# A change to a kernel

A Trainium2 kernel in raw Bass. Each change is traced through the code before it is run; then its result is given, and at the end why.

## The inputs

From the reference program:

~~~python
kernel_name = 'mk_flamingo_gated_d1_seqx_r4_6d0349'
~~~

The reference program's inputs, by name, type and shape:

~~~text
x: float32 [4, 512, 256]
ctx_1024: float32 [4, 1024, 256]
g_xattn: float32 [1]
g_ffn: float32 [1]
L0_xattn_Wq: float32 [256, 256]
L0_xattn_bq: float32 [256]
L0_xattn_Wk: float32 [256, 256]
L0_xattn_bk: float32 [256]
L0_xattn_Wv: float32 [256, 256]
L0_xattn_bv: float32 [256]
L0_xattn_Wo: float32 [256, 256]
L0_xattn_bo: float32 [256]
L0_ffn_gate_w: float32 [256, 8]
L0_ffn_gate_b: float32 [8]
L0_ffn_sw1: float32 [1, 256, 512]
L0_ffn_sb1: float32 [1, 512]
L0_ffn_sw2: float32 [1, 256, 256]
L0_ffn_sb2: float32 [1, 256]
L0_ffn_rw1: float32 [8, 256, 512]
L0_ffn_rb1: float32 [8, 512]
L0_ffn_rw2: float32 [8, 256, 256]
L0_ffn_rb2: float32 [8, 256]
~~~

## The kernel

This version passes the check below. Parts that the changes do not touch are left out, as marked.

~~~python
import math
from contextlib import ExitStack
import concourse.bass as bass
from concourse import mybir
F32 = mybir.dt.float32
F32R = mybir.dt.float32r
BF16 = mybir.dt.bfloat16
ALU = mybir.AluOpType
ACT = mybir.ActivationFunctionType
X_AXIS = mybir.AxisListType.X
P = 128
NB, NQ, NK, D = 4, 512, 1024, 256
NH, DH = 16, 16
DT = D // P
QT = NQ // P
KT = NK // P
HG = 4
NG = NH // HG
UNITS = NB * NG
TERMS = ((0, 0), (0, 1), (1, 0), (1, 1), (0, 2), (2, 0))
SROWS = len(TERMS) * DH
MROWS = SROWS + 3
VW = 32
NE = 9
NR = NE - 1
FF = 256
EARLY = 3
WCOLS = DT * 2 * FF + DT * D
BLK = 512
EPS = 1e-5
SCALE = 1.0 / DH ** 0.5
def build(nc, x, ctx_in, gates, wqkv, bqkv, wo, bo, gate_w, gate_b, wexp, b1, b2, ident, tri, out):
    dram = lambda name, shape, dt: nc.dram_tensor(name, shape, dt, kind="Internal").ap()
# ... lines 34 to 38 left out
    with ExitStack() as es:
        sb = lambda name, shape, dt=F32, st=es: st.enter_context(nc.sbuf_tensor(name, shape, dt))
        ps = lambda name, shape, st=es: st.enter_context(nc.psum_tensor(name, shape, F32))
        sem = lambda name: es.enter_context(nc.semaphore(name))
        xs = sb("xs", [P, NB * QT, D])
        idn = sb("idn", [P, P])
        eW1H = sb("eW1H", [P, EARLY, DT, 2 * FF], F32R)
        eW1L = sb("eW1L", [P, EARLY, DT, 2 * FF], F32R)
        eW2H = sb("eW2H", [P, EARLY, DT, D], F32R)
        eW2L = sb("eW2L", [P, EARLY, DT, D], F32R)
        wraw = sb("wraw", [P, 2, WCOLS])
        trimask = sb("trimask", [P, NR, NR])
        tg_in = sb("tg_in", [P, 2])
        tg = sb("tg", [P, 2])
        bq_s = sb("bq_s", [P, 3, DT])
        gb_s = sb("gb_s", [NR, 1])
        gw_raw = sb("gw_raw", [P, DT, NR])
        gwH = sb("gwH", [P, DT, NR], F32R)
        gwL = sb("gwL", [P, DT, NR], F32R)
        blank = sb("blank", [P, 1])
        none = sb("none", [HG * QT, 1])
        stats = sb("stats", [P, QT, 6])
        mv = sb("mv", [P, QT, 2])
        veps = sb("veps", [P, QT])
        std = sb("std", [P, QT])
        rstd = sb("rstd", [P, QT])
        nt = sb("nt", [P, QT])
        sa = ExitStack()
        a_names = [("parts", [P, 3, DT, 3, BLK], BF16), ("vst", [P, 4, 2, NH, VW], F32), ("kf", [P, 2, BLK], F32),
                   ("wA_raw", [P, 3, DT, D], F32), ("ctxt", [P, 2, QT, D], F32), ("zA", [P, QT, D], F32),
                   ("wAH", [P, 3, DT, D], F32R), ("wAL", [P, 3, DT, D], F32R), ("tH", [P, 3, DT, BLK], F32R),
                   ("tL", [P, 3, DT, BLK], F32R)]
        parts, vst, kf, wA_raw, ctxt, zA, wAH, wAL, tH, tL = (sb(*a, sa) for a in a_names)
        sa.close()
        nbytes = lambda shape, dt: (2 if dt == BF16 else 4) * math.prod(shape[1:])
        z_names = [("zTH", [P, 2, DT, BLK], F32R), ("zTL", [P, 2, DT, BLK], F32R), ("a_in", [P, QT, D], F32),
                   ("aT", [P, DT, BLK], F32), ("wo_s", [P, DT, D], F32), ("bo_s", [P, D], F32),
                   ("z2", [P, QT, D], F32), ("pt", [P, 4, QT, NR], F32), ("small", [P, 3, QT], F32),
                   ("cmp", [P, 2, QT * NR, NR], F32), ("rank", [P, QT * NR], F32), ("cwT", [NE, 2, BLK], F32),
                   ("b1_s", [P, NE, 4], F32), ("b2_s", [NE, D], F32)]
        zTH, zTL, a_in, aT, wo_s, bo_s, z2, pt, small, cmp, rank, cwT, b1_s, b2_s = (sb(*a) for a in z_names)
        lT = cmp[0:NR].rearrange("e a r n -> e (a r n)")
        sB = ExitStack()
        b_names = [("pr", [P, 4, HG, NQ], F32), ("vt", [P, NG, KT, HG * VW], F32), ("osb", [P, NQ], F32),
                   ("rden", [P, QT * HG], F32), ("ast", [P, 2, QT, HG * DH], F32)]
        pr, vt, osb, rden, ast = (sb(*b, sB) for b in b_names)
        over = sum(nbytes(a, t) for _, a, t in a_names) - sum(nbytes(a, t) for _, a, t in z_names + b_names)
        if over > -64:
            sb("gap", [P, over // 4 + 32], F32, sB)
        mneg = sb("mneg", [P, 2, HG * QT], F32, sB)
# ... lines 89 to 96 left out
        lW2L = sb("lW2L", [P, NE - EARLY, DT, D], F32R)
        cwb = sb("cwb", [P, 2, BLK])
        sil = sb("sil", [P, 2, BLK])
        g = sb("g", [P, 2, BLK])
        gH = sb("gH", [P, 2, 2, BLK], F32R)
        gL = sb("gL", [P, 2, 2, BLK], F32R)
        yT = aT
        o_s = z2
        pa = ExitStack()
        psT = ps("psT", [P, DT, BLK], pa)
        psF = ps("psF", [P, DT, BLK], pa)
        psV = ps("psV", [P, 2, 2, D], pa)
        pa.close()
# ... lines 110 to 113 left out
        pb.close()
        psX = ps("psX", [P, 2, BLK])
        psH = ps("psH", [P, 2, 2, BLK])
        psY = ps("psY", [P, 2, BLK])
        psE = psO[:].rearrange("p a t -> p (a t)")
        consts = sem("consts"); idn_in = sem("idn_in")
        wkv_in = sem("wkv_in"); wq_in = sem("wq_in")
        x0_in = sem("x0_in"); x_in = sem("x_in")
        ctx_ld = [sem("ctx_in0"), sem("ctx_in1")]
        c_in = sem("c_in"); v_ld = [sem(f"unit_v_in{s}") for s in range(NG)]
        wA_hi = sem("wA_hi"); wA_ok = sem("wA_ok")
        gw_ok = sem("gw_ok")
        dchain = sem("dve_chain")
        tanh_ok = sem("tanh_ok")
        var_ok = sem("var_ok"); std_ok = sem("std_ok"); z_ok = sem("z_ok")
        t_full = sem("t_full"); t_hi = sem("t_hi"); t_split = sem("t_split")
        f_full = sem("f_full"); f_taken = sem("f_taken"); r_ok = sem("r_ok"); k_ok = sem("k_parts_ok")
        v_full = sem("v_full"); v_taken = sem("v_taken")
        qk_st = [sem(f"parts_stored{c}") for c in range(3)]
        v_st = [sem(f"v_stored{s}") for s in range(4)]
        pads = sem("pads"); ones_k = sem("ones_k"); cw_ones = sem("cw_ones")
        unit_ld = [sem(f"unit_in{s}") for s in range(NG)]
        m_ld = [sem(f"max_in{s}") for s in range(NG)]
        m_full = sem("m_full"); m_free = sem("m_free")
        mt_full = sem("mt_full"); mt_copied = sem("mt_copied"); mt_split = sem("mt_split"); m_chain = sem("m_chain"); none_ok = sem("none_ok")
        s_full = sem("s_full"); e_done = sem("exp_done")
        pv_done = sem("pv_done")
        o_copied = sem("o_copied"); ot_full = sem("ot_full"); o_taken = sem("o_taken")
# ... lines 142 to 155 left out
        def w1(e, part):
            return (eW1H, eW1L)[part][:, e] if e < EARLY else (lW1H, lW1L)[part][:, e - EARLY]
        def w2(e, part):
            return (eW2H, eW2L)[part][:, e] if e < EARLY else (lW2H, lW2L)[part][:, e - EARLY]
        def cw_of(b):
            return cwT[:, bass.ds(b % 2, 1)].rearrange("e a t -> e (a t)")
        TILES = HG * QT
        FIRST = 12
        REST = TILES - FIRST
        AHEAD = TILES + FIRST
        MAX_TURN = 2
        MAX_COPY = 3
        LEAD = 2
        EARLY_PLACES = [(NB - 2, 1, place) for place in ("v1", "v3", "f0", "f1")]
        EARLY_PLACES += [(NB - 2, 2, place) for place in ("f0", "f1")]
        EARLY_PLACES += [(NB - 1, c, place) for c in range(2) for place in ("v1", "v2", "v3", "f0", "f1")]
        def early_tiles(b, c, place):
            if not isinstance(b, int):
                return []
            return [i for i, where in enumerate(EARLY_PLACES) if where == (b, c, place)]
        def max_tiles(u, step):
            for j in (2 * step, 2 * step + 1):
                yield (j, 1, FIRST + j) if j < REST else (j, 2, j - REST)
        def exists(last, u):
            return not last or u < NG
        block = es.enter_context(nc.Block())
        @block.sync
        def _(sp):
            sp.dma_start(ctxt[:, 0], ctx_in[0, 0:BLK].rearrange("(t p) d -> p t d", p=P)).then_inc(ctx_ld[0], 16)
            sp.dma_start(idn[:], ident).then_inc(idn_in, 16)
            sp.dma_start(wA_raw[:, 1:3], wqkv[:, 1:3]).then_inc(wkv_in, 16)
            sp.dma_start(ctxt[:, 1], ctx_in[0, BLK:2 * BLK].rearrange("(t p) d -> p t d", p=P)).then_inc(ctx_ld[1], 16)
            sp.dma_start(wA_raw[:, 0], wqkv[:, 0]).then_inc(wq_in, 16)
            sp.dma_start(xs[:, 0:QT, :], x[0].rearrange("(t p) d -> p t d", p=P)).then_inc(x0_in, 16)
            sp.dma_start(tg_in[:], gates).then_inc(consts, 16)
            sp.dma_start(bq_s[:], bqkv).then_inc(consts, 16)
            sp.dma_start(gw_raw[:], gate_w).then_inc(consts, 16)
            sp.dma_start(gb_s[:], gate_b).then_inc(consts, 16)
            sp.dma_start(trimask[:], tri).then_inc(consts, 16)
            for b in range(1, NB):
                sp.dma_start(xs[:, b * QT:(b + 1) * QT, :],
                             x[b].rearrange("(t p) d -> p t d", p=P)).then_inc(x_in, 16)
            def stores(b, load_next, before_last=None):
                if load_next:
                    for h in range(2):
                        sp.wait_ge(t_full, 6 * b + 2 * h + 2)
                        sp.dma_start(ctxt[:, h], ctx_in[b + 1, h * BLK:(h + 1) * BLK].rearrange(
                            "(t p) d -> p t d", p=P)).then_inc(ctx_ld[h], 16)
                for c in range(3):
                    if c == 2 and before_last:
                        before_last()
                    if c < 2:
                        for s in range(2):
                            slot = 2 * c + s
                            sp.wait_ge(v_taken, 2 + 4 * b + slot + 1)
                            sp.dma_start(v_pad[b, 2 * slot:2 * slot + 2].rearrange("t p c -> p t c"),
                                         vst[:, slot].rearrange("p t h v -> p t (h v)")).then_inc(v_st[slot], 16)
                    for m in range(DT):
                        sp.wait_ge(k_ok, 2 + 6 * b + 2 * c + m + 1)
                        dst = q_parts[b] if c == 2 else k_parts[b, :, :, c * BLK:(c + 1) * BLK]
                        sp.dma_start(dst[:, m * P:(m + 1) * P, :].rearrange("s p t -> p s t"),
                                     parts[:, c, m]).then_inc(qk_st[c], 16)
            def load_unit(b, u):
                for t, (qp, kp) in enumerate(TERMS):
                    rows = slice(t * DH, (t + 1) * DH)
                    heads = slice(u * HG * DH, (u + 1) * HG * DH)
                    sp.dma_start(qst[rows, u], q_parts[b, qp, heads, :].rearrange("(h d) t -> d h t", d=DH)
                                 ).then_inc(unit_ld[u], 16)
                    sp.dma_start(kst[rows, u], k_parts[b, kp, heads, :].rearrange("(h d) t -> d h t", d=DH)
                                 ).then_inc(unit_ld[u], 16)
            def load_values(b, u):
                sp.dma_start(vt[:, u], v_pad[b, :, :, u * HG * VW:(u + 1) * HG * VW].rearrange("k p c -> p k c")
                             ).then_inc(v_ld[u], 16)
            def load_max(b, u):
                for s in range(3):
                    sp.dma_start(qst[SROWS + s:SROWS + s + 1, u], msb[:, u % 2, s, :]).then_inc(m_ld[u], 16)
            def first_unit():
                for c in range(3):
                    sp.wait_ge(qk_st[c], 32 + 32)
                load_unit(0, 0)
# ... lines 236 to 240 left out
            def first_max():
                sp.wait_ge(mt_split, 1)
                load_max(0, 0)
            stores(NB - 1, False)
            first_max()
            sp.wait_ge(f_full, 6 + 6 * NB)
            for s in range(4):
                sp.wait_ge(v_st[s], 16 + 16)
# ... lines 249 to 258 left out
            def unit_dmas(b, u, last):
                if exists(last, u + 1):
                    sp.wait_ge(mt_split, 4 * b + u + 2)
                    load_max(b, (u + 1) % NG)
                if not last:
                    sp.wait_ge(pv_done, 4 + KT * (4 * b + u + 1))
                    load_unit(b + 1, u)
                    load_values(b + 1, u)
                sp.wait_ge(o_taken, 4 * b + u + 2)
                sp.dma_start(attn[b, :, :, u * HG * DH:(u + 1) * HG * DH], ast[:, u % 2]).then_inc(a_st[u % 2], 16)
# ... lines 269 to 282 left out
            def store_weights(b):
                sp.wait_ge(cwt_ok, b + 1)
                cols = bass.ds(b * BLK, BLK)
                sp.dma_start(cw_rows[:, cols], cw_of(b)[0:NR]).then_inc(cw_st, 16)
            def broadcast_weights(b, e):
                sp.wait_ge(g_ok, 2 + 18 * b + (2 * (e - 1) if e > 2 else 0))
                row = cw_rows[e - 1:e, bass.ds(b * BLK, BLK)]
                sp.dma_start(cwb[:, e % 2, :], row.to_broadcast([P, BLK])).then_inc(cwb_ld[e % 2], 16)
            def expert_dmas(b, last):
                for e in range(3, NE):
                    broadcast_weights(b, e)
                if not last:
                    sp.wait_ge(at_full, b + 2)
                    sp.dma_start(a_in[:], attn[(b + 2) % NB]).then_inc(a_ld, 16)
                    store_weights(b + 1)
                    sp.wait_ge(cw_st, 16 * (b + 2))
                    for e in (1, 2):
                        broadcast_weights(b + 1, e)
                sp.wait_ge(y_taken, b + 2)
                sp.dma_start(out[b].rearrange("(t p) d -> p t d", p=P), o_s[:]).then_inc(out_st, 16)
            sp.wait_ge(at_full, 1)
            sp.dma_start(a_in[:], attn[1]).then_inc(a_ld, 16)
            store_weights(0)
            sp.wait_ge(ot_full, UNITS)
            sp.wait_ge(cw_st, 16)
            for e in (1, 2):
                broadcast_weights(0, e)
            with sp.Fori(0, NB - 1) as b:
                expert_dmas(b, False)
            expert_dmas(NB - 1, True)
            sp.wait_ge(out_st, 16 + 16 * NB)
            sp.wait_ge(a_ld, 16 * (NB + 1))
        @block.gpsimd
        def _(pool):
            for s, n in ((f_full, 6), (t_split, 2), (f_taken, 2), (k_ok, 2), (v_taken, 2), (m_free, 2), (e_done, 2),
                         (pv_done, 4), (o_taken, 1), (g_ok, 2), (w2_done, 2), (y_taken, 1), (out_st, 16)):
                pool.sem_inc(s, n)
            for c in range(3):
                pool.sem_inc(qk_st[c], 32)
            for s in range(4):
                pool.sem_inc(v_st[s], 16)
            for s in range(2):
                pool.sem_inc(a_st[s], 16)
            nc.gpsimd.memset(none[:], 0.0).then_inc(none_ok, 1)
            pool.wait_ge(none_ok, 1)
            nc.gpsimd.memset(vst[:, :, :, :, DH:VW].rearrange("p a b h v -> p (a b h) v"), 0.0).then_inc(pool_c, 1)
            pool.wait_ge(pool_c, 1)
            nc.gpsimd.memset(vst[:, :, :, :, DH:DH + 1].rearrange("p a b h v -> p (a b h) v"), 1.0).then_inc(pads, 1)
            pool.wait_ge(pads, 1)
            nc.gpsimd.memset(kst[SROWS:MROWS], 1.0).then_inc(ones_k, 1)
            pool.wait_ge(ones_k, 1)
            def split_max(n, parity):
                pool.wait_ge(mt_copied, n + 1)
                nc.gpsimd.tensor_tensor(msb[:, parity, 0], mcp[:], none[:].to_broadcast([HG * QT, P]), ALU.subtract).then_inc(m_chain, 1)
                pool.wait_ge(m_chain, 3 * n + 1)
                nc.gpsimd.tensor_tensor(mcp[:], mcp[:], msb[:, parity, 0], ALU.subtract).then_inc(m_chain, 1)
                pool.wait_ge(m_chain, 3 * n + 2)
                nc.gpsimd.tensor_tensor(msb[:, parity, 1], mcp[:], none[:].to_broadcast([HG * QT, P]), ALU.subtract).then_inc(m_chain, 1)
                pool.wait_ge(m_chain, 3 * n + 3)
                nc.gpsimd.tensor_tensor(msb[:, parity, 2], mcp[:], msb[:, parity, 1], ALU.subtract
                                        ).then_inc(mt_split, 1)
            def third_parts(b):
                for c in range(3):
                    for m in range(DT):
                        pool.wait_ge(r_ok, 6 * b + 2 * c + m + 1)
                        nc.gpsimd.tensor_tensor(parts[:, c, m, 2], kf[:, m], parts[:, c, m, 1],
                                                ALU.subtract).then_inc(k_ok, 1)
            pool.wait_ge(z_ok, 1)
            nc.gpsimd.dma_start(wraw[:, 0], wexp[0]).then_inc(raw_ld[0], 16)
            nc.gpsimd.dma_start(wraw[:, 1], wexp[1]).then_inc(raw_ld[1], 16)
# ... lines 353 to 357 left out
            for s in range(4):
                pool.wait_ge(v_st[s], 16 + 16 * NB)
            pool.wait_ge(f_full, 6 + 6 * NB)
            nc.gpsimd.memset(cwT[:], 1.0).then_inc(cw_ones, 1)
            pool.wait_ge(cw_ones, 1)
            def prepare(e, r, outs):
                nw1 = DT * 2 * FF
                base = 1 + 3 * e
                hi1, lo1, hi2, lo2 = outs
                raw1, raw2 = wraw[:, r, 0:nw1], wraw[:, r, nw1:WCOLS]
                nc.gpsimd.tensor_copy(hi1, raw1).then_inc(pool_c, 1)
                pool.wait_ge(pool_c, base + 1)
                nc.gpsimd.tensor_tensor(lo1, raw1, hi1.bitcast(F32), ALU.subtract).then_inc(pool_c, 1)
                nc.gpsimd.tensor_copy(hi2, raw2).then_inc(pool_c, 1)
                pool.wait_ge(pool_c, base + 3)
                nc.gpsimd.tensor_tensor(lo2, raw2, hi2.bitcast(F32), ALU.subtract).then_inc(w_ok, 1)
                pool.wait_ge(w_ok, e + 1)
            def flat(tensors, e):
                return tuple(t[:, bass.ds(e, 1)].rearrange("p a k c -> p (a k c)") for t in tensors)
# ... lines 377 to 389 left out
            for s in range(2):
                pool.wait_ge(a_st[s], 16 + 16 * UNITS // 2)
            for e in range(EARLY, NE):
                r = e % 2
                pool.wait_ge(raw_ld[r], 16 * (e // 2 + 1))
                prepare(e, r, flat((lW1H, lW1L, lW2H, lW2L), e - EARLY))
                if e + 2 < NE:
                    nc.gpsimd.dma_start(wraw[:, r], wexp[e + 2]).then_inc(raw_ld[r], 16)
        @block.scalar
        def _(act):
            def sqrt_of(n):
                act.wait_ge(var_ok, n)
                nc.scalar.activation(std[:], veps[:], ACT.Sqrt).then_inc(std_ok, 1)
            def weights_high(part):
                nc.scalar.copy(wAH[:, part].rearrange("p a k c -> p (a k c)"),
                               wA_raw[:, part].rearrange("p a k c -> p (a k c)")).then_inc(wA_hi, 1)
            act.wait_ge(wkv_in, 16)
            weights_high(slice(1, 3))
            def high(b, c):
                act.wait_ge(f_full, 6 * b + 2 * c + 2)
                for k in range(DT):
                    act.wait_ge(t_full, 6 * b + 2 * c + k + 1)
                    nc.scalar.copy(tH[:, c, k], psT[:, k]).then_inc(t_hi, 1)
            def biased(b, c):
                for m in range(DT):
                    i = 6 * b + 2 * c + m
                    act.wait_ge(f_full, 6 + i + 1)
                    act.wait_ge(k_ok, i + 1)
                    act.wait_ge(qk_st[c], 32 * (b + 1))
                    bias = bq_s[:, 0 if c == 2 else 1, m:m + 1]
                    nc.scalar.activation(kf[:, m], psF[:, m], ACT.Identity, bias=bias)
                    nc.scalar.activation(parts[:, c, m, 0], psF[:, m], ACT.Identity,
                                         bias=bias).then_inc(f_taken, 1)
            def values(b, c):
                for s in range(2):
                    slot = 2 * c + s
                    act.wait_ge(v_full, 4 * b + slot + 1)
                    act.wait_ge(v_st[slot], 16 * (b + 1))
                    nc.scalar.copy(vst[:, slot, :, :, 0:DH], psV[:, s].rearrange("p t (h d) -> p t h d", d=DH)
                                   ).then_inc(v_taken, 1)
            def phase_a(b, last):
                values(b, 0)
                biased(b, 0)
                high(b, 2)
                if not last:
                    sqrt_of(b + 2)
                values(b, 1)
                biased(b, 1)
                if not last:
                    high(b + 1, 0)
                biased(b, 2)
                if not last:
                    high(b + 1, 1)
            def copy_max(n, parity):
                act.wait_ge(mt_full, n + 1)
                nc.scalar.copy(mcp[:], psO[0:TILES, parity, 0:P]).then_inc(mt_copied, 1)
            high(0, 0)
            high(0, 1)
# ... lines 448 to 458 left out
            def exponentials(s, slot, j):
                if j == 0:
                    act.wait_ge(pv_done, s + 1)
                act.wait_ge(s_full, 4 * s + j + 1)
                nc.scalar.activation(pr[:, slot, j], psS[:, j % 2], ACT.Exp, scale=SCALE).then_inc(e_done, 1)
            for s in range(LEAD):
                for j in range(HG):
                    exponentials(s, s % 4, j)
            def unit_exps(b, u, last):
                n = 4 * b + u
                for k in range(KT):
                    ahead = exists(last, u + (k + LEAD) // KT)
                    for j in range(HG):
# ... lines 472 to 476 left out
                        if k == KT - 1 and j == 1:
                            act.wait_ge(pv_done, 4 + KT * (n + 1))
                            nc.scalar.copy(osb[:], psO[:, u % 2]).then_inc(o_copied, 1)
                    if last and u == NG - 1 and k in router and k < KT - 1:
                        router[k](0)
            def r_attn(b):
                act.wait_ge(at_full, b + 1)
                for k in range(DT):
                    nc.scalar.activation(aT[:, k], psX[:, k], ACT.Identity,
                                         bias=bq_s[:, 2, k:k + 1]).then_inc(at_ok, 1)
            def r_sqrt(b):
                sqrt_of(NB + 1 + b)
            def r_high(b):
                act.wait_ge(zt_full, b + 1)
                for k in range(DT):
                    nc.scalar.copy(zTH[:, bass.ds(b % 2, 1), k].rearrange("p a c -> p (a c)"), psX[:, k]).then_inc(zt_hi, 1)
            def r_logits(b):
                act.wait_ge(lg_full, b + 1)
                nc.scalar.activation(lT[:], psX[0:NR, 0], ACT.Identity, bias=gb_s[:, 0:1]).then_inc(lg_sb, 1)
            def r_exp(b):
                act.wait_ge(d_ok, b + 1)
                nc.scalar.activation(pt[:, 1], pt[:, 0], ACT.Exp).then_inc(ex_ok, 1)
            def r_cwt(b):
                act.wait_ge(cwt_full, b + 1)
                nc.scalar.copy(cw_of(b)[0:NR], psX[0:NR, 0]).then_inc(cwt_ok, 1)
            router = {0: r_attn, 2: r_sqrt, 3: r_high, 4: r_logits, 5: r_exp, 7: r_cwt}
            with act.Fori(0, NB - 1) as b:
# ... lines 504 to 510 left out
            def silu(b, e, j):
                act.wait_ge(h_full, 18 * b + 2 * e + j + 1)
                nc.scalar.activation(sil[:, j], psH[:, j, 0], ACT.Silu, bias=b1_s[:, e, j:j + 1]).then_inc(sil_ok, 1)
            def gated_high(b, e, j):
                if j == 0:
                    act.wait_ge(w2_done, 9 * b + (e + 1 if e else 2))
                act.wait_ge(g_ok, 2 + 18 * b + 2 * e + j + 1)
                nc.scalar.copy(gH[:, e % 2, j], g[:, j]).then_inc(gh_ok, 1)
            def sum_copy(b):
                act.wait_ge(w2_done, 2 + 9 * (b + 1))
                for m in range(DT):
                    nc.scalar.copy(yT[:, m], psY[:, m]).then_inc(y_copied, 1)
            for s in range(2):
                act.wait_ge(a_st[s], 16 + 16 * UNITS // 2)
# ... lines 525 to 529 left out
            def experts(b, last):
                for e in range(1, NE):
                    for j in range(2):
                        silu(b, e, j)
                        gated_high(b, e, j)
                    if not last and e - 1 in router:
                        router[e - 1](b + 1)
                if not last:
                    silu(b + 1, 0, 0)
                sum_copy(b)
                if not last:
                    gated_high(b + 1, 0, 0)
                    silu(b + 1, 0, 1)
# ... lines 543 to 547 left out
        def _(dve):
            V = nc.vector
            def chain(ins, value):
                ins.then_inc(dchain, 1)
                dve.wait_ge(dchain, value)
            NORM1, NORM2 = 3, 7
            def variances(rows, base):
                V.memset(blank[:], 0.0)
                for t in range(QT):
                    last = V.bn_stats(stats[:, t], rows(t))
                chain(last, base + 1)
                V.memset(blank[:], 0.0)
                for t in range(QT):
                    last = V.bn_aggr(mv[:, t], stats[:, t])
                chain(last, base + 2)
                V.tensor_scalar(veps[:], mv[:, :, 1], EPS, None, ALU.add).then_inc(var_ok, 1)
            def normalise(rows, dst, done, nth, base):
                dve.wait_ge(std_ok, nth)
                chain(V.reciprocal(rstd[:], std[:]), base + 1)
                chain(V.tensor_tensor(nt[:], rstd[:], rstd[:], ALU.mult), base + 2)
                chain(V.tensor_tensor(nt[:], nt[:], veps[:], ALU.mult), base + 3)
                chain(V.tensor_scalar(nt[:], nt[:], -0.5, 1.5, ALU.mult, ALU.add), base + 4)
                chain(V.tensor_tensor(rstd[:], rstd[:], nt[:], ALU.mult), base + 5)
                for t in range(QT):
                    last = V.tensor_scalar(dst[:, t], rows(t), mv[:, t, 0:1], rstd[:, t:t + 1],
                                           ALU.subtract, ALU.mult)
                last.then_inc(done, 1)
            def x_rows(b):
                return lambda t: xs[:, bass.ds(b * QT + t, 1)].rearrange("p a d -> p (a d)")
            def low(b, c):
                for k in range(DT):
                    dve.wait_ge(t_hi, 6 * b + 2 * c + k + 1)
                    V.tensor_tensor(tL[:, c, k], psT[:, k], tH[:, c, k].bitcast(F32),
                                    ALU.subtract).then_inc(t_split, 1)
            def early_tile(i):
                dve.wait_ge(m_full, i + 1)
                V.tensor_reduce(mneg[:, 0, i:i + 1], psE, X_AXIS, ALU.max, negate=True).then_inc(m_free, 1)
            def early(b, c, place):
                for i in early_tiles(b, c, place):
                    early_tile(i)
            def second_parts(b, c, base):
                for t in range(QT):
                    early(b, c, f"v{t}")
                for m in range(DT):
                    early(b, c, f"f{m}")
                    dve.wait_ge(f_taken, 2 + 6 * b + 2 * c + m + 1)
                    chain(V.tensor_tensor(kf[:, m], kf[:, m], parts[:, c, m, 0], ALU.subtract), base + m + 1)
                    V.tensor_copy(parts[:, c, m, 1], kf[:, m]).then_inc(r_ok, 1)
            def weights_low(nth, part):
                dve.wait_ge(wA_hi, nth)
                V.tensor_tensor(wAL[:, part].rearrange("p a k c -> p (a k c)"),
                                wA_raw[:, part].rearrange("p a k c -> p (a k c)"),
                                wAH[:, part].bitcast(F32).rearrange("p a k c -> p (a k c)"),
                                ALU.subtract).then_inc(wA_ok, 1)
# ... lines 602 to 606 left out
            variances(x_rows(0), 0)
            normalise(x_rows(0), zA, z_ok, 1, 2)
            A_LINKS = 2 + 5 + 6
            def phase_a(b, last):
                base = b * A_LINKS + 7
                second_parts(b, 0, base)
                low(b, 2)
                if not last:
                    dve.wait_ge(x_in, 16 * (NB - 1))
                    variances(x_rows(b + 1), base + 2)
                    second_parts(b, 1, base + 4)
                    low(b + 1, 0)
                    normalise(x_rows(b + 1), zA, z_ok, b + 2, base + 6)
                    second_parts(b, 2, base + 11)
                    low(b + 1, 1)
                else:
                    second_parts(b, 1, base + 2)
                    second_parts(b, 2, base + 4)
# ... lines 625 to 633 left out
            def reduce_tile(t, parity, i):
                dve.wait_ge(m_full, t + 1)
                V.tensor_reduce(mneg[:, parity, i:i + 1], psM[:, i % 2], X_AXIS, ALU.max,
                                negate=True).then_inc(m_free, 1)
            for i in range(FIRST):
                reduce_tile(TILES + i, 1, i)
            B1 = B0
            U_LINKS = 1
            def unit(b, u, last):
# ... lines 643 to 653 left out
                o = psO[:, u % 2].rearrange("p (h v) -> p h v", v=VW)
                used = U_LINKS if exists(last, u + 1) else RL + 1
                chain(V.reciprocal(rden[:], o[:, :, DH]), links + used)
                dve.wait_ge(a_st[u % 2], 16 * (2 * b + u // 2 + 1))
                V.tensor_tensor(ast[:, u % 2].rearrange("p t (h d) -> p (t h) d", d=DH), o[:, :, 0:DH],
                                rden[:].unsqueeze(2).to_broadcast([P, QT * HG, DH]), ALU.mult).then_inc(o_taken, 1)
            def r_residual(b, base):
                if not isinstance(b, int):
                    dve.wait_ge(out_st, 16 * b)
                dve.wait_ge(wo_full, b + 1)
                V.tensor_tensor(z2[:], psX[:].rearrange("p a (t d) -> p (a t) d", d=D),
                                bo_s[:].unsqueeze(1).to_broadcast([P, QT, D]), ALU.add).then_inc(dchain, 1)
                dve.wait_ge(dchain, base + 1)
                rows = xs[:, bass.ds(b * QT, QT)]
                chain(V.scalar_tensor_tensor(out=rows, in0=z2[:], scalar=tg[:, 0:1], in1=rows, op0=ALU.mult,
                                             op1=ALU.add), base + 2)
                variances(x_rows(b), base + 2)
            def r_norm(b, base):
                normalise(x_rows(b), z2, z2_ok, NB + 1 + b, base)
            def r_low(b, base):
                for k in range(DT):
                    dve.wait_ge(zt_hi, 2 * b + k + 1)
                    V.tensor_tensor(zTL[:, bass.ds(b % 2, 1), k].rearrange("p a c -> p (a c)"), psX[:, k],
                                    zTH[:, bass.ds(b % 2, 1), k].bitcast(F32).rearrange("p a c -> p (a c)"),
                                    ALU.subtract).then_inc(zt_ok, 1)
            def r_shift(b, base):
                dve.wait_ge(lt_full, b + 1)
                lg = psX[:, 1, 0:QT * NR].rearrange("p (t e) -> p t e", e=NR)
                chain(V.tensor_reduce(small[:, 0], lg, X_AXIS, ALU.max, negate=True), base + 1)
                V.tensor_tensor(pt[:, 0], lg, small[:, 0].unsqueeze(2).to_broadcast([P, QT, NR]),
                                ALU.add).then_inc(d_ok, 1)
# ... lines 685 to 707 left out
            RL = 17
# ... lines 709 to 718 left out
            E_LINKS = 2 * NR + RL
            def gate(b, e, j, value):
                dve.wait_ge(sil_ok, 18 * b + 2 * e + j + 1)
                if e:
                    if j == 0:
                        dve.wait_ge(cwb_ld[e % 2], 16 * (4 * b + (e + 1) // 2))
                    chain(V.tensor_tensor(sil[:, j], sil[:, j], cwb[:, e % 2], ALU.mult), value)
                elif not isinstance(b, int):
                    dve.wait_ge(gl_ok, 18 * b - 1 + j)
                V.scalar_tensor_tensor(out=g[:, j], in0=psH[:, j, 1], scalar=b1_s[:, e, 2 + j:3 + j],
                                       in1=sil[:, j], op0=ALU.add, op1=ALU.mult).then_inc(g_ok, 1)
            def gated_low(b, e, j):
                dve.wait_ge(gh_ok, 18 * b + 2 * e + j + 1)
                V.tensor_tensor(gL[:, e % 2, j], g[:, j], gH[:, e % 2, j].bitcast(F32),
                                ALU.subtract).then_inc(gl_ok, 1)
# ... lines 734 to 738 left out
            def experts(b, last):
                links = C1 + E_LINKS * b
                count = 0
                for e in range(1, NE):
# ... lines 743 to 747 left out
                    gated_low(b, e, 0)
                    if not last and e - 1 in router:
                        f, before = router[e - 1]
                        f(b + 1, links + count)
                        count += {1: 4, 2: 5, 3: 0, 5: 1, 6: 7}[e - 1]
                gated_low(b, NE - 1, 1)
                if not last:
                    gate(b + 1, 0, 0, 0)
                    gate(b + 1, 0, 1, 0)
                    gated_low(b + 1, 0, 0)
                dve.wait_ge(yt_full, b + 1)
                if last:
                    dve.wait_ge(out_st, 16 * (b + 1))
                V.scalar_tensor_tensor(out=o_s[:], in0=psY[:].rearrange("p a (t d) -> p (a t) d", d=D),
                                       scalar=tg[:, 1:2], in1=xs[:, bass.ds(b * QT, QT)], op0=ALU.mult,
                                       op1=ALU.add).then_inc(y_taken, 1)
            with dve.Fori(0, NB - 1) as b:
                experts(b, False)
            experts(NB - 1, True)
        @block.tensor
        def _(pe):
            mm, tr = nc.tensor.matmul, nc.tensor.transpose
            pe.wait_ge(idn_in, 16)
            def turn(b, c):
                src = zA if c == 2 else ctxt[:, c]
                if c == 2:
                    pe.wait_ge(z_ok, b + 1)
                else:
                    pe.wait_ge(ctx_ld[c], 16 * (b + 1))
                for k in range(DT):
                    pe.wait_ge(t_split, 6 * b + 2 * c + k + 1)
                    for t in range(QT):
                        last = tr(psT[:, k, t * P:(t + 1) * P], src[:, t, k * P:(k + 1) * P], idn[:])
                    last.then_inc(t_full, 1)
            def turn_max(n, parity, tiles, first=False):
                pe.wait_ge(m_free, 2 + tiles)
                if not first:
                    pe.wait_ge(o_taken, n)
                tr(psO[0:TILES, parity, 0:P], mneg[:, parity], idn[:]).then_inc(mt_full, 1)
            def early(b, c, place):
                for i in early_tiles(b, c, place):
                    if i == 0:
                        pe.wait_ge(unit_ld[0], 16 * 12)
                    else:
                        pe.wait_ge(m_free, 2 + i)
                    h, qt = divmod(i, QT)
                    for half in range(2):
                        last = mm(psE[:, half * BLK:(half + 1) * BLK],
                                  qst[0:SROWS, 0, h, qt * P:(qt + 1) * P],
                                  kst[0:SROWS, 0, h, half * BLK:(half + 1) * BLK], start=True, stop=True)
                    last.then_inc(m_full, 1)
            def project(b, c):
                pe.wait_ge(t_split, 2 + 6 * b + 2 * c + 2)
                terms = ((wAH, tH), (wAL, tH), (wAH, tL))
                if c < 2:
                    for t in range(QT):
                        if t % 2 == 0:
                            pe.wait_ge(v_taken, 4 * b + 2 * c + t // 2 + 1)
                        for i, (wt, tt) in enumerate(terms):
                            for k in range(DT):
                                last = mm(psV[:, t // 2, t % 2], tt[:, c, k, t * P:(t + 1) * P], wt[:, 2, k],
                                          start=(i == 0 and k == 0), stop=(i == 2 and k == DT - 1))
                        if t % 2:
                            last.then_inc(v_full, 1)
                        early(b, c, f"v{t}")
                w = 0 if c == 2 else 1
                if c == 2:
                    pe.wait_ge(wA_ok, 2)
                for m in range(DT):
                    pe.wait_ge(f_taken, 6 * b + 2 * c + m + 1)
                    for i, (wt, tt) in enumerate(terms):
                        for k in range(DT):
                            last = mm(psF[:, m], wt[:, w, k, m * P:(m + 1) * P], tt[:, c, k],
                                      start=(i == 0 and k == 0), stop=(i == 2 and k == DT - 1))
                    last.then_inc(f_full, 1)
                    early(b, c, f"f{m}")
                    if m == 0 and c == 2 and isinstance(b, int) and b == NB - 1:
                        turn_max(0, 0, TILES, first=True)
            def phase_a(b, last):
                project(b, 0)
                turn(b, 2)
                project(b, 1)
                if not last:
                    turn(b + 1, 0)
                project(b, 2)
                if not last:
                    turn(b + 1, 1)
            turn(0, 0)
            turn(0, 1)
            pe.wait_ge(wA_ok, 1)
            with pe.Fori(0, NB - 2) as b:
                phase_a(b, False)
            phase_a(NB - 2, False)
            phase_a(NB - 1, True)
            def max_tile(t, slot, i):
                h, qt = divmod(i, QT)
                pe.wait_ge(m_free, t + 1)
                for half in range(2):
                    last = mm(psM[:, i % 2, half * BLK:(half + 1) * BLK],
                              qst[0:SROWS, slot, h, qt * P:(qt + 1) * P],
                              kst[0:SROWS, slot, h, half * BLK:(half + 1) * BLK], start=True, stop=True)
                last.then_inc(m_full, 1)
            def score_tile(s, slot, kt, j):
                pe.wait_ge(e_done, 4 * s + j + 1)
                mm(psS[:, j % 2], kst[:, slot, j, kt * P:(kt + 1) * P], qst[:, slot, j], start=True,
                   stop=True).then_inc(s_full, 1)
            pe.wait_ge(f_taken, 2 + 6 * NB)
            pe.wait_ge(v_taken, 2 + 4 * NB)
            pe.wait_ge(ones_k, 1)
            pe.wait_ge(unit_ld[1], 16 * 12)
            BEFORE = 5
# ... lines 859 to 866 left out
            def values(b, u, k):
                n = 4 * b + u
                if k == 0:
                    pe.wait_ge(mt_copied, n + 1)
                    pe.wait_ge(v_ld[u], 16 * (b + 1))
                pe.wait_ge(e_done, 2 + 4 * (8 * n + k + 1))
                for j in range(HG):
                    last = mm(psO[j * VW:(j + 1) * VW, u % 2], vt[:, u, k, j * VW:(j + 1) * VW], pr[:, k % 4, j],
                              start=(k == 0), stop=(k == KT - 1), skip_group_check=True)
                last.then_inc(pv_done, 1)
            def unit(b, u, last):
# ... lines 878 to 885 left out
                    def score(j):
                        if ahead:
                            score_tile(8 * n + k + LEAD, slot, kt, j)
# ... lines 889 to 902 left out
                for t in range(QT):
                    fin = tr(psO[:, u % 2, t * P:(t + 1) * P], osb[:, t * P:(t + 1) * P], idn[:])
                fin.then_inc(ot_full, 1)
            def r_attn(b):
                pe.wait_ge(a_ld, 16 * (b + 1))
                if not isinstance(b, int):
                    pe.wait_ge(cwt_ok, b)
                for k in range(DT):
                    for t in range(QT):
                        last = tr(psX[:, k, t * P:(t + 1) * P], a_in[:, t, k * P:(k + 1) * P], idn[:])
                last.then_inc(at_full, 1)
            def r_wo(b):
                pe.wait_ge(at_ok, 2 * b + 2)
                for t in range(QT):
                    for k in range(DT):
                        last = mm(psX[:, t // 2, (t % 2) * D:(t % 2 + 1) * D], aT[:, k, t * P:(t + 1) * P], wo_s[:, k],
                                  start=(k == 0), stop=(k == DT - 1))
                last.then_inc(wo_full, 1)
            def r_turn(b):
                pe.wait_ge(z2_ok, b + 1)
                for k in range(DT):
                    for t in range(QT):
                        last = tr(psX[:, k, t * P:(t + 1) * P], z2[:, t, k * P:(k + 1) * P], idn[:])
                last.then_inc(zt_full, 1)
            def zt(part, b, k):
                return (zTH, zTL)[part][:, bass.ds(b % 2, 1), k].rearrange("p a c -> p (a c)")
            def r_logits(b):
                pe.wait_ge(zt_ok, 2 * b + 2)
                for i, (wt, part) in enumerate(((gwH, 0), (gwL, 0), (gwH, 1))):
                    for k in range(DT):
                        last = mm(psX[0:NR, 0], wt[:, k], zt(part, b, k), start=(i == 0 and k == 0),
                                  stop=(i == 2 and k == DT - 1))
                last.then_inc(lg_full, 1)
            def r_lturn(b):
                pe.wait_ge(lg_sb, b + 1)
                for t in range(QT):
                    last = mm(psX[:, 1, t * NR:(t + 1) * NR], lT[:, t * P:(t + 1) * P], idn[0:NR, 0:NR],
                              start=True, stop=True)
                last.then_inc(lt_full, 1)
            def r_cturn(b):
                pe.wait_ge(cw_ok, b + 1)
                for t in range(QT):
                    last = tr(psX[0:NR, 0, t * P:(t + 1) * P], pt[:, 3, t], idn[:])
                last.then_inc(cwt_full, 1)
            router = {0: r_attn, 1: r_wo, 3: r_turn, 4: r_logits, 5: r_lturn, 7: r_cturn}
# ... lines 948 to 951 left out
            for u in range(NG):
                if u == NG - 1:
                    pe.wait_ge(c_in, 16 * 4)
                    pe.wait_ge(gw_ok, 1)
                    pe.wait_ge(m_free, 2 + UNITS * TILES)
                unit(NB - 1, u, True)
            def second(b, e, k, stop=False):
                pe.wait_ge(gl_ok, 18 * b + 2 * e + k + 1)
                if e == 0 and k == 0:
                    pe.wait_ge(y_taken, b + 1)
                for m in range(DT):
                    for i, (part, gt) in enumerate(((0, gH), (1, gH), (0, gL))):
                        last = mm(psY[:, m], w2(e, part)[:, k, m * P:(m + 1) * P], gt[:, e % 2, k],
                                  start=(e == 0 and k == 0 and i == 0), stop=(stop and i == 2))
                if k:
                    last.then_inc(w2_done, 1)
            def first(b, e, j):
                pe.wait_ge(g_ok, 18 * b + 2 * e + j + 1)
                for ab in range(2):
                    m = 2 * ab + j
                    for i, (wp, zp) in enumerate(((0, 0), (1, 0), (0, 1))):
                        for k in range(DT):
                            last = mm(psH[:, j, ab], w1(e, wp)[:, k, m * P:(m + 1) * P], zt(zp, b, k),
                                      start=(i == 0 and k == 0), stop=(i == 2 and k == DT - 1))
                last.then_inc(h_full, 1)
            def turn_sum(b):
                pe.wait_ge(y_copied, 2 * b + 2)
                for t in range(QT):
                    for m in range(DT):
                        last = tr(psY[:, t // 2, (t % 2) * D + m * P:(t % 2) * D + (m + 1) * P],
                                  yT[:, m, t * P:(t + 1) * P], idn[:])
                last.then_inc(yt_full, 1)
            def experts(b, last):
                for e in range(1, NE):
# ... lines 986 to 989 left out
                    second(b, e - 1, 1)
                    if not last and e - 1 in router:
                        router[e - 1](b + 1)
                if not last:
                    pe.wait_ge(zt_ok, 2 * b + 4)
                    first(b + 1, 0, 0)
# ... lines 996 to 999 left out
                second(b, NE - 1, 1, stop=True)
                if not last:
                    first(b + 1, 0, 1)
                turn_sum(b)
# ... lines 1004 to 1007 left out
            first(0, 0, 1)
            pe.wait_ge(o_taken, UNITS + 1)
            with pe.Fori(0, NB - 1) as b:
                experts(b, False)
            experts(NB - 1, True)
def kernel(x, ctx_1024, g_xattn, g_ffn, L0_xattn_Wq, L0_xattn_bq, L0_xattn_Wk, L0_xattn_bk, L0_xattn_Wv,
           L0_xattn_bv, L0_xattn_Wo, L0_xattn_bo, L0_ffn_gate_w, L0_ffn_gate_b, L0_ffn_sw1, L0_ffn_sb1,
           L0_ffn_sw2, L0_ffn_sb2, L0_ffn_rw1, L0_ffn_rb1, L0_ffn_rw2, L0_ffn_rb2):
    import numpy as np
    import concourse.bacc as bacc
    from concourse.bass_utils import run_bass_kernel_spmd
    def rows(w):
        w = np.asarray(w)
        return w.reshape(w.shape[0] // P, P, w.shape[1]).transpose(1, 0, 2)
    def spread(v, n=P):
        return np.broadcast_to(np.asarray(v), (n, np.asarray(v).shape[0]))
    w1 = np.concatenate([np.asarray(L0_ffn_sw1), np.asarray(L0_ffn_rw1)])
    w2 = np.concatenate([np.asarray(L0_ffn_sw2), np.asarray(L0_ffn_rw2)])
    b1 = np.concatenate([np.asarray(L0_ffn_sb1), np.asarray(L0_ffn_rb1)])
    arrays = {
        "x": x, "ctx": ctx_1024,
        "gates": spread(np.concatenate([np.asarray(g_xattn), np.asarray(g_ffn)])),
        "wqkv": np.stack([rows(np.asarray(w).T) for w in (L0_xattn_Wq, L0_xattn_Wk, L0_xattn_Wv)], axis=1),
        "bqkv": np.stack([np.asarray(v).reshape(DT, P).T for v in (L0_xattn_bq, L0_xattn_bk, L0_xattn_bv)], axis=1),
        "wo": rows(np.asarray(L0_xattn_Wo).T), "bo": spread(L0_xattn_bo),
        "gate_w": rows(L0_ffn_gate_w), "gate_b": np.asarray(L0_ffn_gate_b).reshape(NR, 1),
        "wexp": np.stack([np.concatenate([rows(a).reshape(P, -1), rows(c).reshape(P, -1)], axis=1)
                          for a, c in zip(w1, w2)]),
        "b1": b1.reshape(NE, 4, P).transpose(2, 0, 1),
        "b2": np.concatenate([np.asarray(L0_ffn_rb2), np.asarray(L0_ffn_sb2)]),
        "ident": np.eye(P, dtype=np.float32),
        "tri": np.broadcast_to(np.tril(np.ones((NR, NR), np.float32), -1), (P, NR, NR)),
    }
    arrays = {k: np.ascontiguousarray(v) for k, v in arrays.items()}
    nc = bacc.Bacc("TRN2", target_bir_lowering=False, num_devices=1)
    args = [nc.dram_tensor(k, v.shape, mybir.dt.from_np(v.dtype), kind="ExternalInput").ap()
            for k, v in arrays.items()]
    out = nc.dram_tensor("out", (NB, NQ, D), F32, kind="ExternalOutput").ap()
    build(nc, *args, out)
    r = run_bass_kernel_spmd(nc, [arrays], core_ids=[0])
    return r.results[0]["out"]
~~~

## The check

Each version is built for the chip and then run in the instruction-level simulator with its race detector on. The run must end, and the outputs must be finite and agree with the reference within bounds. A version can fail by a data race, a semaphore race, a deadlock, NaN or inf, wrong values, a read of memory that it has not written, or a refusal by the build. The simulator fills memory that was never written with NaN and refuses most reads of bytes that still belong to an earlier tile.

## Change 1, to the kernel above

~~~diff
--- before.py
+++ after.py
@@ -65,7 +65,7 @@
         nt = sb("nt", [P, QT])
         sa = ExitStack()
         a_names = [("parts", [P, 3, DT, 3, BLK], BF16), ("vst", [P, 4, 2, NH, VW], F32), ("kf", [P, 2, BLK], F32),
-                   ("wA_raw", [P, 3, DT, D], F32), ("ctxt", [P, 2, QT, D], F32), ("zA", [P, QT, D], F32),
+                   ("wA_raw", [P, 3, DT, D], F32), ("ctxt", [P, 2, DT, BLK], F32), ("zA", [P, QT, D], F32),
                    ("wAH", [P, 3, DT, D], F32R), ("wAL", [P, 3, DT, D], F32R), ("tH", [P, 3, DT, BLK], F32R),
                    ("tL", [P, 3, DT, BLK], F32R)]
         parts, vst, kf, wA_raw, ctxt, zA, wAH, wAL, tH, tL = (sb(*a, sa) for a in a_names)
@@ -181,10 +181,10 @@
         block = es.enter_context(nc.Block())
         @block.sync
         def _(sp):
-            sp.dma_start(ctxt[:, 0], ctx_in[0, 0:BLK].rearrange("(t p) d -> p t d", p=P)).then_inc(ctx_ld[0], 16)
+            sp.dma_start(ctxt[:, 0], ctx_in[0, :, 0:BLK].rearrange("(k p) t -> p k t", p=P)).then_inc(ctx_ld[0], 16)
             sp.dma_start(idn[:], ident).then_inc(idn_in, 16)
             sp.dma_start(wA_raw[:, 1:3], wqkv[:, 1:3]).then_inc(wkv_in, 16)
-            sp.dma_start(ctxt[:, 1], ctx_in[0, BLK:2 * BLK].rearrange("(t p) d -> p t d", p=P)).then_inc(ctx_ld[1], 16)
+            sp.dma_start(ctxt[:, 1], ctx_in[0, :, BLK:2 * BLK].rearrange("(k p) t -> p k t", p=P)).then_inc(ctx_ld[1], 16)
             sp.dma_start(wA_raw[:, 0], wqkv[:, 0]).then_inc(wq_in, 16)
             sp.dma_start(xs[:, 0:QT, :], x[0].rearrange("(t p) d -> p t d", p=P)).then_inc(x0_in, 16)
             sp.dma_start(tg_in[:], gates).then_inc(consts, 16)
@@ -198,9 +198,9 @@
             def stores(b, load_next, before_last=None):
                 if load_next:
                     for h in range(2):
-                        sp.wait_ge(t_full, 6 * b + 2 * h + 2)
-                        sp.dma_start(ctxt[:, h], ctx_in[b + 1, h * BLK:(h + 1) * BLK].rearrange(
-                            "(t p) d -> p t d", p=P)).then_inc(ctx_ld[h], 16)
+                        sp.wait_ge(t_split, 6 * b + 2 * h + 2)
+                        sp.dma_start(ctxt[:, h], ctx_in[b + 1, :, h * BLK:(h + 1) * BLK].rearrange(
+                            "(k p) t -> p k t", p=P)).then_inc(ctx_ld[h], 16)
                 for c in range(3):
                     if c == 2 and before_last:
                         before_last()
@@ -314,7 +314,7 @@
             sp.wait_ge(a_ld, 16 * (NB + 1))
         @block.gpsimd
         def _(pool):
-            for s, n in ((f_full, 6), (t_split, 2), (f_taken, 2), (k_ok, 2), (v_taken, 2), (m_free, 2), (e_done, 2),
+            for s, n in ((f_full, 6), (f_taken, 2), (k_ok, 2), (v_taken, 2), (m_free, 2), (e_done, 2),
                          (pv_done, 4), (o_taken, 1), (g_ok, 2), (w2_done, 2), (y_taken, 1), (out_st, 16)):
                 pool.sem_inc(s, n)
             for c in range(3):
@@ -407,9 +407,12 @@
             weights_high(slice(1, 3))
             def high(b, c):
                 act.wait_ge(f_full, 6 * b + 2 * c + 2)
+                if c < 2:
+                    act.wait_ge(ctx_ld[c], 16 * (b + 1))
                 for k in range(DT):
-                    act.wait_ge(t_full, 6 * b + 2 * c + k + 1)
-                    nc.scalar.copy(tH[:, c, k], psT[:, k]).then_inc(t_hi, 1)
+                    if c == 2:
+                        act.wait_ge(t_full, 2 * b + k + 1)
+                    nc.scalar.copy(tH[:, c, k], psT[:, k] if c == 2 else ctxt[:, c, k]).then_inc(t_hi, 1)
             def biased(b, c):
                 for m in range(DT):
                     i = 6 * b + 2 * c + m
@@ -577,7 +580,7 @@
             def low(b, c):
                 for k in range(DT):
                     dve.wait_ge(t_hi, 6 * b + 2 * c + k + 1)
-                    V.tensor_tensor(tL[:, c, k], psT[:, k], tH[:, c, k].bitcast(F32),
+                    V.tensor_tensor(tL[:, c, k], psT[:, k] if c == 2 else ctxt[:, c, k], tH[:, c, k].bitcast(F32),
                                     ALU.subtract).then_inc(t_split, 1)
             def early_tile(i):
                 dve.wait_ge(m_full, i + 1)
@@ -768,16 +771,11 @@
         def _(pe):
             mm, tr = nc.tensor.matmul, nc.tensor.transpose
             pe.wait_ge(idn_in, 16)
-            def turn(b, c):
-                src = zA if c == 2 else ctxt[:, c]
-                if c == 2:
-                    pe.wait_ge(z_ok, b + 1)
-                else:
-                    pe.wait_ge(ctx_ld[c], 16 * (b + 1))
+            def turn(b):
+                pe.wait_ge(z_ok, b + 1)
                 for k in range(DT):
-                    pe.wait_ge(t_split, 6 * b + 2 * c + k + 1)
                     for t in range(QT):
-                        last = tr(psT[:, k, t * P:(t + 1) * P], src[:, t, k * P:(k + 1) * P], idn[:])
+                        last = tr(psT[:, k, t * P:(t + 1) * P], zA[:, t, k * P:(k + 1) * P], idn[:])
                     last.then_inc(t_full, 1)
             def turn_max(n, parity, tiles, first=False):
                 pe.wait_ge(m_free, 2 + tiles)
@@ -797,7 +795,7 @@
                                   kst[0:SROWS, 0, h, half * BLK:(half + 1) * BLK], start=True, stop=True)
                     last.then_inc(m_full, 1)
             def project(b, c):
-                pe.wait_ge(t_split, 2 + 6 * b + 2 * c + 2)
+                pe.wait_ge(t_split, 6 * b + 2 * c + 2)
                 terms = ((wAH, tH), (wAL, tH), (wAH, tL))
                 if c < 2:
                     for t in range(QT):
@@ -825,15 +823,9 @@
                         turn_max(0, 0, TILES, first=True)
             def phase_a(b, last):
                 project(b, 0)
-                turn(b, 2)
+                turn(b)
                 project(b, 1)
-                if not last:
-                    turn(b + 1, 0)
                 project(b, 2)
-                if not last:
-                    turn(b + 1, 1)
-            turn(0, 0)
-            turn(0, 1)
             pe.wait_ge(wA_ok, 1)
             with pe.Fori(0, NB - 2) as b:
                 phase_a(b, False)
@@ -1025,7 +1017,7 @@
     w2 = np.concatenate([np.asarray(L0_ffn_sw2), np.asarray(L0_ffn_rw2)])
     b1 = np.concatenate([np.asarray(L0_ffn_sb1), np.asarray(L0_ffn_rb1)])
     arrays = {
-        "x": x, "ctx": ctx_1024,
+        "x": x, "ctx": np.asarray(ctx_1024).transpose(0, 2, 1),
         "gates": spread(np.concatenate([np.asarray(g_xattn), np.asarray(g_ffn)])),
         "wqkv": np.stack([rows(np.asarray(w).T) for w in (L0_xattn_Wq, L0_xattn_Wk, L0_xattn_Wv)], axis=1),
         "bqkv": np.stack([np.asarray(v).reshape(DT, P).T for v in (L0_xattn_bq, L0_xattn_bk, L0_xattn_bv)], axis=1),
~~~

### Trace

1. The diff, in order.
 - `a_names`: `ctxt` goes from `[P, 2, QT, D]` to `[P, 2, DT, BLK]`.
 - SP start: the two context loads take feature-major slices of `ctx_in`.
 - `stores`: the reload of `ctxt[:, h]` waits on `t_split` instead of `t_full`.
 - Pool: the initial `sem_inc` of 2 on `t_split` goes.
 - ACT `high`: for c < 2 it waits on `ctx_ld[c]` and copies from `ctxt`; for c == 2 it waits for `t_full` at `2 * b + k + 1`.
 - DVE `low`: for c < 2 it reads `ctxt`, not `psT`.
 - PE `turn`: only the `zA` case stays, without waits on `ctx_ld` or `t_split`.
 - PE `project`: the wait loses its 2.
 - PE `phase_a` and start: five context turns go.
 - Host: `ctx` is transposed to (NB, D, NK).

2. Shapes and bytes of `ctxt`. Before: 2 * 4 * 256 * 4 = 8192 bytes per partition. After: 2 * 2 * 512 * 4 = 8192. `over` and all later addresses are unchanged. `ctx_in[0, :, 0:BLK]` is [256, 512]; `"(k p) t -> p k t"` gives [128, 2, 512], the shape of `ctxt[:, 0]`. The innermost run is 2 KiB on both sides, and dim 0 of the SBUF side is the partition.

3. Values. The removed transpose put `ctxt[token p, t, k*128 + f]` at `psT[f, k, t*128 + p]`. The new `ctxt[f, c, k, t]` holds feature k*128 + f of token c*512 + t, from `transpose(0, 2, 1)` with `ascontiguousarray`. The axes agree, so `tH` and `tL` get the same numbers. The dram tensor takes `v.shape`, so the slices of (4, 256, 1024) are in range. For the last batch, `ctx_in[3, :, 512:1024]` is in range too.

4. Operands. `nc.scalar.copy(tH[:, c, k], ctxt[:, c, k])` is [128, 512] fp32 from SBUF to F32R, as `weights_high` also does. The DVE `tensor_tensor` now has two SBUF inputs, `ctxt` and `tH`. The Trainium skill's VectorE page warns of a hang when two SBUF inputs start in different quadrants; both start at partition 0. `weights_low` has the same form. This raises nothing.

5. Counts on `t_split`. The only printed increments are in `low`, two each. DVE order is low(0,0), low(0,1) (the calls are in left-out lines 602 to 606, but the later counts need them), then low(0,2), low(1,0), low(1,1), low(1,2). After low(b,c) the value is 6b + 2c + 2. `project(0, 0)` waits for 2, `project(0, 2)` for 6, `project(2, 1)` for 16, `project(3, 2)` for 24. Each is exactly the matching `low`. The old wait was 2 higher with 2 preloaded, so the meaning is the same.

6. Counts on `t_full`. Now only `turn(b)` increments, two per batch. `high(b, 2)` waits for 2b+1 and 2b+2: 1 and 2 for b=0, 7 and 8 for b=3. The total is 8. No printed line still uses the old scale; the `stores` wait moved. The left-out ranges on SP and ACT cannot be read for another use.

7. Removed waits: may `turn(b)` overwrite `psT` while it is read? Its readers are now only `high(b-1, 2)` and `low(b-1, 2)`. Before `turn(1)`, PE has passed `project(0, 2)`'s wait for `t_split` 6, which is met only when low(0,2) has completed. Each `low` waits on `t_hi`, attached to the ACT copy, so ACT's read is also finished. For b=3 the wait is 18, already passed by project(2,2). For b=0 there is no earlier reader. Within a turn, k=0 and k=1 are separate banks (512 fp32 each), and ACT reads bank k only after `t_full` for k. No collision is found.

8. Is `ctxt` landed before it is read? ACT waits `ctx_ld[c] >= 16 * (b + 1)`: 16 for b=0, 64 for b=3. Each slot has its own semaphore and one DMA in flight. DVE reads after `t_hi`, which is incremented by a copy that follows ACT's wait, so it is ordered through ACT.

9. May the reload overwrite `ctxt` while it is read? `stores(b)` waits `t_split >= 6b + 2h + 2`, meaning low(b,h) complete; its `t_hi` waits put ACT's read before that. For b=0: 2 and 4. For b=2: 14 and 16. Keeping the old `t_full` here would have been wrong, but it was changed. Two increments of `ctx_ld[h]` cannot mix: the second DMA is issued after a chain that includes the first wait.

10. Overwriting `tH` and `tL`. ACT's `high(b+1, 0)` can run without PE's transpose now. It waits `f_full >= 6b + 8`; with 6 preloaded, that is 6b+2 real increments, i.e. both m groups of project(b,0). The skill's TensorE page states that MATMULs complete in program order, so the value matmuls before them are finished. `high(b+1, 1)` waits 6b+10, which is project(b,1). DVE's `tL` write follows by `t_hi`.

11. `zA`: `normalise(x_rows(b + 1), zA, ...)` is behind `low(b, 2)` on DVE, whose `t_hi` wait needs `high(b,2)`, which needs both `t_full` of `turn(b)`. The transposes have read `zA` by then.

12. Is there a cycle? Start: ACT high(0,0) needs `f_full` 2 (6 preloaded) and `ctx_ld[0]` 16, an unconditional load. PE goes to project(0,0) at `t_split` 2. `turn(0)` needs `z_ok` 1, made by DVE without PE. ACT then does values(0,0), biased(0,0), high(0,2), all fed. In phase b, ACT's high(b+1,0) needs the load issued at the head of stores(b). SP reaches it once stores(b-1) ends, which needs `k_ok` 2+6b: third_parts(b-1,2), from biased(b-1,2), which stands before high(b,1) on ACT. The head then needs `t_split` 6b+4, i.e. low(b,1), the last step of DVE phase b-1. That low needs only ACT high(b,1), whose load was issued in stores(b-1). No loop closes. For the middle trip b=1: SP waits 8 and 10, DVE reaches 10 at the end of phase 0, and ACT high(2,0) follows.

13. PE with fewer turns: project(b,2) now directly follows project(b,1). It waits for `t_split` 6b+6, i.e. low(b,2) after `turn(b)`, and for `f_taken` as before. DVE's low(b+1,0) waits `t_hi` 6b+7; high(b+1,0) sits after biased(b,1), whose `k_ok` needs are met by second_parts(b,0), earlier on DVE. This also moves.

14. Aliases after phase A. In the allocations, `parts` 18432, `vst` 16384, `kf` 4096, `wA_raw` 6144 put `ctxt` at 45056 to 53248. The `z_names` tensors end at about 39744, so `pr` covers about 39744 to 72512 and overlays `ctxt`. The new last readers are ACT high(3,1) and DVE low(3,1). `pr` is written by ACT `exponentials` after `s_full`. PE increments that after project(3,1), which waited `t_split` 22, and low(3,1) is count 22. DVE's read is thus ordered before the write, and ACT's read via `t_hi`. For `psT` banks reused in phase B, project(3,2) waited for 24, the last low, before any later PE write; readers on other engines follow PE's results.

15. Left-out lines in ACT's and DVE's starts call `high`/`low` helpers and Fori loops; the counts above fit them only if their order is unchanged, and the diff does not touch them.

16. Weighing. No fault was found. The riskiest new access is DVE's late read of `ctxt` against the reload DMA; it is closed by `sp.wait_ge(t_split, 6 * b + 2 * h + 2)`. The dropped `psT` guard is closed by `pe.wait_ge(t_split, 6 * b + 2 * c + 2)` of the preceding project(b-1, 2). The forecast is a pass, with the remaining risk in unseen uses of `t_full` or `t_split`.

Verdict before the run: it passes the check (chance of passing: 93 in 100).

### Result

The version passed the check.

## Why change 1 passed

A near version failed with a semaphore race:

~~~text
SemaphoreRace: SP (I-67) waits for semaphore $123 t_split >= 4, which can be met by Pool (I-638) (incremented it to 2), DVE (I-2477) (incremented it to 3), DVE (I-2479) (incremented it to 4) and also by DVE (I-2477) (incremented it to 3), DVE (I-2479) (incremented it to 4), DVE (I-2481) (incremented it to 5), DVE (I-2483) (incremented it to 6): on hardware the wait may pass after either.
~~~

From that version to this one:

~~~diff
--- before.py
+++ after.py
@@ -199,5 +199,5 @@
                 if load_next:
                     for h in range(2):
-                        sp.wait_ge(t_split, 2 + 6 * b + 2 * h + 2)
+                        sp.wait_ge(t_split, 6 * b + 2 * h + 2)
                         sp.dma_start(ctxt[:, h], ctx_in[b + 1, :, h * BLK:(h + 1) * BLK].rearrange(
                             "(k p) t -> p k t", p=P)).then_inc(ctx_ld[h], 16)
@@ -315,5 +315,5 @@
         @block.gpsimd
         def _(pool):
-            for s, n in ((f_full, 6), (t_split, 2), (f_taken, 2), (k_ok, 2), (v_taken, 2), (m_free, 2), (e_done, 2),
+            for s, n in ((f_full, 6), (f_taken, 2), (k_ok, 2), (v_taken, 2), (m_free, 2), (e_done, 2),
                          (pv_done, 4), (o_taken, 1), (g_ok, 2), (w2_done, 2), (y_taken, 1), (out_st, 16)):
                 pool.sem_inc(s, n)
@@ -775,5 +775,4 @@
                 pe.wait_ge(z_ok, b + 1)
                 for k in range(DT):
-                    pe.wait_ge(t_split, 6 * b + k + 1)
                     for t in range(QT):
                         last = tr(psT[:, k, t * P:(t + 1) * P], zA[:, t, k * P:(k + 1) * P], idn[:])
@@ -797,5 +796,5 @@
                     last.then_inc(m_full, 1)
             def project(b, c):
-                pe.wait_ge(t_split, 2 + 6 * b + 2 * c + 2)
+                pe.wait_ge(t_split, 6 * b + 2 * c + 2)
                 terms = ((wAH, tH), (wAL, tH), (wAH, tL))
                 if c < 2:
~~~

The easiest place to break was the counting on `t_split`. In the passing kernel before the change, Pool preloaded it by 2, and `turn(0, 0)` made PE wait for `t_split >= 1` before its first transpose. Only Pool's increment could meet that wait, because DVE's first `low` needs the `t_full` of that same turn. Pool was therefore ordered before every DVE increment.

The change removes that turn for context. `high(0, 0)` now reads `ctxt`, so DVE can increment without PE having seen Pool's 2.

The near version kept the preload and `sp.wait_ge(t_split, 2 + 6 * b + 2 * h + 2)`, which is 4 for b=0, h=0. The message names both ways to reach 4: Pool's 2 plus two DVE increments, or four DVE increments with Pool's missing. Its remaining PE wait in `turn`, `pe.wait_ge(t_split, 6 * b + k + 1)`, comes only after `project(0, 0)`, too late to order Pool first.

This version drops `(t_split, 2)` and the wait in `turn`, and lowers the waits in `stores` and `project` by 2. All printed increments then come from DVE's `low`, in one order, so 2 means `low(0, 0)` is done. The rule comes from the message: a wait that different increments can meet is a race when an increment that it did not count is ordered neither after the wait nor after the increments that it counted.

The trace in hindsight. The forecast was right. Step 5 decided it: the only printed increments are in `low`, and the waits 2, 6, 16 and 24 recount correctly. It stopped at "the meaning is the same", which holds for the counts. It did not ask whether a preload would still be ordered once `turn(0, 0)` was gone, which is the fault of the near version. One count in step 1 is false: the diff removes four context `turn` calls, two at the start and two in `phase_a`, not five; nothing later rests on it.

Steps 7, 9, 10 and 14 close the `psT`, `ctxt`, `tH` and overlay risks with correct semaphore counts. Steps 5 and 15 rested on left-out lines for DVE's first `low` calls, and steps 6 and 16 left open unseen uses of `t_full` and `t_split`. The pass settles those doubts for the checker; no chip run is shown.

To carry over. When a change removes the first waits on a semaphore that another engine preloads, check that something still orders the preload before the increments that a later wait does not count, or orders those increments after that wait; otherwise enough such increments may meet the wait without it, as in the near version. Removing the preload and lowering every wait by the same number leaves one ordered source.
